# A change to a kernel

A Trainium2 kernel in raw Bass. Each change is traced through the code before it is run; then its result is given, and at the end why.

## The inputs

From the reference program:

~~~python
kernel_name = 'mk_cond_seq_d2_seqx_r4_0ed798'
~~~

The reference program's inputs, by name, type and shape:

~~~text
x: float32 [8, 512, 256]
itok_B_0_15: int32 [8]
itok_B_34_63: int32 [8]
fside_Bx16xSxS_0: float32 [8, 16, 512, 512]
mask_Bx1xSxS_bk0: bool [8, 1, 512, 512]
L0_cond_down_W: float32 [64, 256]
L0_cond_down_b: float32 [64]
L0_cond_up_W: float32 [256, 64]
L0_cond_up_b: float32 [256]
L0_cond_expert_W: float32 [16, 64, 64]
L0_cond_expert_b: float32 [16, 64]
L0_cond_domain_emb: float32 [16, 64]
L0_cond_ln_gamma: float32 [256]
L0_cond_ln_beta: float32 [256]
L1_cond_W_ada: float32 [256, 512]
L1_cond_b_ada: float32 [512]
L1_cond_Wq: float32 [256, 256]
L1_cond_bq: float32 [256]
L1_cond_Wk: float32 [256, 256]
L1_cond_bk: float32 [256]
L1_cond_Wv: float32 [256, 256]
L1_cond_bv: float32 [256]
L1_cond_Wo: float32 [256, 256]
L1_cond_bo: float32 [256]
L1_cond_W1: float32 [256, 1024]
L1_cond_b1: float32 [1024]
L1_cond_W2: float32 [1024, 256]
L1_cond_b2: float32 [256]
L1_cond_g2: float32 [256]
L1_cond_beta2: float32 [256]
~~~

## The kernel

This version passes the check below. Parts that the changes do not touch are left out, as marked.

~~~python
from contextlib import ExitStack
import numpy as np
import concourse.bass as bass
from concourse import mybir
F32 = mybir.dt.float32
BF16 = mybir.dt.bfloat16
I32 = mybir.dt.int32
U8 = mybir.dt.uint8
ALU = mybir.AluOpType
ACT = mybir.ActivationFunctionType
P = 128
B, S, D = 8, 512, 256
H, HD = 16, 16
A, E = 64, 16
F = 1024
EPS = 1e-5
CH = 256
NCH = B * S // CH
CT = D // P
FT = F // P
GH = 4
TI = 32
KT = S // P
LAG = 4
PV_AT, CTXT_AT, CTXN_AT, NORM_AT = 6, 10, 13, 14
MASKED = 1e30
BIG = 3.0e38
K_SLOTS = 5
RUNS = [(0, 3, 1), (48, 3, 2), (96, 2, 0)]
W1_AT = (3, 4, 8, 9, 13, 14, 16, 17)
TANH_AT, GATE_AT = (5, 10, 15, 18), (6, 11, 16, 19)
W2_AT = (19, 20, 21, 26, 27, 28, 29, 30)
SPLIT_Q, SPLIT_K = (3, 4, 8, 10), (14, 15, 17, 18)
GATE = 1.702 / 2
FIRST, LAST = -3, NCH + 2
PRE_CHAIN, QKV_CHAIN, MID_CHAIN, FFN_CHAIN = 5, 6, 1, 4
VEC = {"bq": 0, "bk": 2, "g2": 4, "beta2": 6, "b1": 8, "down_b": 16, "freq": 17}
TWO_PI = 2 * np.pi
# ... lines 39 to 41 left out
MAGIC = 1.5 * 2.0**23
PI_IN = 3.1415925
def stages(i):
    return dict(attn=0 <= i < NCH, prev=1 <= i <= NCH, nxt=0 <= i + 1 < NCH, pre=0 <= i + 3 < NCH,
                qkv=0 <= i + 2 < NCH, mid=0 <= i - 2 < NCH, ffn=0 <= i - 3 < NCH)
def wait(eng, sem, value):
    if isinstance(value, int) and value <= 0:
        return
    eng.wait_ge(sem, value)
def apart(eng):
    eng.nop(nofuse=True)
def each_iteration(eng, body):
    for i in range(FIRST, 3):
        body(i, **stages(i))
    with eng.Fori(3, NCH - 3) as i:
        body(i, **stages(3))
    for i in range(NCH - 3, LAST + 1):
        body(i, **stages(i))
def build(nc, x, t_tok, e_tok, bias, mask, downT, upT, up_b, expertT, expert_be, gamma, beta,
          w_ada, b_ada, wq, wk, wv, bv, wo, bo, w1, w2, b2, vecs, ident_in, out):
    x_v = x.rearrange("(c j p) d -> c p j d", j=2, p=P)
    out_v = out.rearrange("(c j p) d -> c p j d", j=2, p=P)
    bias_v = bias.rearrange("h (q p) k -> h p q k", p=P)
    mask_v = mask.rearrange("b (q p) k -> b p q k", p=P)
    def dram(name, shape, dt):
        return nc.dram_tensor(name, shape, dt, kind="Internal").ap()
# ... lines 68 to 72 left out
    emb_d = dram("emb_rows", (B, 2 * D), F32)
    ew_d = dram("expert_rows", (B, A, A + 1), F32)
    xs_v = xs_d.rearrange("(c j p) d -> c p j d", j=2, p=P)
    ctx_v = ctx_d.rearrange("(c j p) d -> c p j d", j=2, p=P)
    v_v = v_d.rearrange("(c j p) d -> c p j d", j=2, p=P)
    v_b = v_d.rearrange("(b k p) d -> b p k d", k=KT, p=P)
    ctx_b = ctx_d.rearrange("(b k p) d -> b p k d", k=KT, p=P)
    with ExitStack() as ctx:
        def sb(name, shape, dt=F32):
            return ctx.enter_context(nc.sbuf_tensor(name, shape, dt))
        def ps(name):
            return ctx.enter_context(nc.psum_tensor(name, [P, 512], F32))
        def sem(name):
            return ctx.enter_context(nc.semaphore(name))
# ... lines 87 to 116 left out
        xin = sb("xin", [P, 2, D])
# ... lines 118 to 121 left out
        ewx = sb("ewx", [P, A + 1])
        mod = sb("mod", [P, 2 * D])
# ... lines 124 to 127 left out
        vs = sb("vs", [P, 2, D])
        st = sb("st", [P, 2, 6])
# ... lines 130 to 160 left out
        def w1_bank(p):
            return pv if p == 3 else lc
        names = """setup_in up_zero u_zero setup_chain setup_dve setup_act setup_pe idx_ready expert_in setup_store
            mask_in mask_ready masked sc_ready smax probs pt_ready copied_v copied_a pv_done ctxT_ready
            ctxn_tr ctx_norm dve_rinv x_in p_xt a_xt p_down a_gelu p_exp a_h2 p_up d_x1 d_mv0 g_rs0
            mod_in d_mv1 g_rs1 d_xm p_xt1 a_xt1 p_q p_k a_q a_k d_qs d_ks p_v d_v g_xs xs_out qkv_out pre_chain
            pool_pre cx_in p_ct a_ct p_wo d_x2 d_mv2 g_rs2 g_x2b d_hn p_ht a_hT mid_chain pool_mid
            p_w1 a_th d_act p_w2 d_out ffn_chain qkv_chain out_out""".split()
        s = {n: sem(n) for n in names}
# ... lines 170 to 173 left out
        SETUP_LOADS = 20
        STACK_LOADS = 6
        QKV_STORES = 3 + K_SLOTS + 1
        block = ctx.enter_context(nc.Block())
        @block.sync
        def _(sp):
            def wait(eng, sem, value):
                if isinstance(value, int) and value <= 0:
                    return
                eng.wait_ge(sem, value)
                if not isinstance(value, int):
                    apart(eng)
            def load_bias(i, hh):
                wait(sp, s["pt_ready"], TI * i + 4 * hh - 12)
                sp.dma_start(bias_s[:, hh % GH, :, :],
                             bias_v[bass.ds(8 * i + hh, 1)].rearrange("h p q k -> (h p) q k")
                             ).then_inc(bias_in[hh % GH], 16)
            def load_mask(i):
                wait(sp, s["mask_ready"], i)
                sp.dma_start(mask_raw[:, :, :],
                             mask_v[bass.ds(i // 2, 1)].rearrange("b p q k -> (b p) q k")
                             ).then_inc(s["mask_in"], 16)
            def load_stack(i, g):
                head = (i % 2) * 8 + GH * g
                wait(sp, s["sc_ready"], TI * (i - 1) + 16 * (g + 1))
                for row, parts, k0 in RUNS:
                    n = parts * HD
                    qsrc = q_d[bass.ds(i // 2, 1), bass.ds(head, GH), 0:n, :]
                    ksrc = k_d[bass.ds(i // 2, 1), bass.ds(head, GH), k0 * HD:k0 * HD + n, :]
                    sp.dma_start(stq[g][row:row + n], qsrc.rearrange("b h r t -> (b r) h t")
                                 ).then_inc(stack_in[g], 16)
                    sp.dma_start(stk[g][row:row + n], ksrc.rearrange("b h r t -> (b r) h t")
                                 ).then_inc(stack_in[g], 16)
            def load_v(i, g):
                wait(sp, s["pv_done"], 2 * (i - 1) + g + 1)
                col = ((i % 2) * 8 + GH * g) * HD
                sp.dma_start(v_s[g][:, :, 0:GH * HD],
                             v_b[bass.ds(i // 2, 1), :, :, bass.ds(col, GH * HD)].rearrange(
                                 "b p k d -> (b p) k d")).then_inc(v_in[g], 16)
            def store_ctx(i, g):
                wait(sp, s["ctx_norm"], 2 * i + g + 1)
                col = ((i % 2) * 8 + GH * g) * HD
                sp.dma_start(ctx_b[bass.ds(i // 2, 1), :, :, bass.ds(col, GH * HD)].rearrange(
                    "b p k d -> (b p) k d"), cn[g][:, :, :]).then_inc(ctx_out[g], 16)
            def rows(view, c):
                return view[bass.ds(c, 1)].rearrange("c p j d -> (c p) j d")
            loads = [(ident[:, :], ident_in), (down_w[:, :, :], downT.rearrange("(c p) a -> p c a", p=P)),
                     (up_w[0:A, :], upT), (wq_s[:, :, :], wq.rearrange("(c p) n -> p c n", p=P)),
                     (wk_s[:, :, :], wk.rearrange("(c p) n -> p c n", p=P)),
                     (wv_s[:, :, :], wv.rearrange("(c p) n -> p c n", p=P)),
# ... lines 224 to 226 left out
                     (w_ada_s, w_ada.rearrange("(c p) n -> p c n", p=P)),
                     (gamma_r[:, :], gamma.to_broadcast([P, D])), (beta_r[:, :], beta.to_broadcast([P, D])),
                     (bo_r[:, :], bo.to_broadcast([P, D])), (bv_r[:, :], bv.to_broadcast([P, D])),
                     (b2_r[:, :], b2.to_broadcast([P, D])), (vec[:, :], vecs),
# ... lines 231 to 244 left out
            sp.wait_ge(s["setup_dve"], 1)
            sp.dma_start(ew_d.rearrange("b a o -> a b o"), ew_fin).then_inc(s["setup_store"], 16)
            sp.wait_ge(s["setup_dve"], 2)
            sp.dma_start(emb_d, emb_s).then_inc(s["setup_store"], 16)
            sp.wait_ge(s["setup_store"], 32)
            def store_parts(c, dst, slot, part, off):
                sp.dma_start(
                    dst[bass.ds(c // 2, 1), :, slot * HD:(slot + 1) * HD,
                        bass.ds((c % 2) * CH, CH)].rearrange("b h d t -> (b d) h t"),
                    qkb[:, part, off:off + 2 * CH].rearrange("p (m t) -> p m t", m=2)
                ).then_inc(s["qkv_out"], 16)
            def body(i, attn, prev, nxt, pre, qkv, mid, ffn):
                a, c, m, f = i + 3, i + 2, i - 2, i - 3
                if pre:
                    wait(sp, s["d_xm"], a)
                    sp.dma_start(xin[:, :, :], rows(x_v, a)).then_inc(s["x_in"], 16)
                    wait(sp, s["p_exp"], a)
                    wait(sp, s["a_h2"], a)
                    sp.dma_start(ewx[0:A, :], ew_d[bass.ds(a // 2, 1)].rearrange("b a o -> (b a) o")
                                 ).then_inc(s["x_in"], 16)
                    sp.dma_start(mod[:, :], emb_d[bass.ds(a // 2, 1)].to_broadcast([P, 2 * D])
                                 ).then_inc(s["mod_in"], 16)
                if attn:
                    load_stack(i, 1)
                    load_bias(i, 3)
                    load_bias(i, 4)
                if qkv:
                    wait(sp, s["d_v"], c + 1)
                    sp.dma_start(rows(v_v, c), vs[:, :, :]).then_inc(s["qkv_out"], 16)
                if attn:
                    load_v(i, 1)
                if qkv:
                    wait(sp, s["d_qs"], c + 1)
                    for n in range(3):
                        store_parts(c, q_d, n, n, 0)
                if attn:
                    load_bias(i, 5)
                if prev:
                    store_ctx(i - 1, 1)
                if attn:
                    load_bias(i, 6)
                if nxt:
                    load_mask(i + 1)
                if mid:
                    for g in range(2):
                        wait(sp, ctx_out[g], 16 * i if prev else 16 * NCH)
                    wait(sp, s["xs_out"], 16 * (i + 3) if qkv else 16 * NCH)
                    wait(sp, s["p_ct"], m)
                    wait(sp, s["p_ht"], m)
                    sp.dma_start(cin[:, :, :], rows(ctx_v, m)).then_inc(s["cx_in"], 16)
                    sp.dma_start(xsin[:, :, :], rows(xs_v, m)).then_inc(s["cx_in"], 16)
                if qkv:
                    wait(sp, s["d_ks"], c + 1)
                    for n in range(K_SLOTS):
                        store_parts(c, k_d, n, n % 3, 2 * CH)
                if attn:
                    load_bias(i, 7)
                if nxt:
                    wait(sp, s["qkv_out"], 16 * QKV_STORES * (c + 1 if qkv else NCH))
                    load_stack(i + 1, 0)
                    load_bias(i + 1, 0)
                    load_v(i + 1, 0)
                    load_bias(i + 1, 1)
                if pre:
                    wait(sp, s["g_xs"], a + 1)
                    sp.dma_start(rows(xs_v, a), xs[:, :, :]).then_inc(s["xs_out"], 16)
                if attn:
                    store_ctx(i, 0)
                if nxt:
                    load_bias(i + 1, 2)
                if ffn:
                    wait(sp, s["d_out"], f + 1)
                    sp.dma_start(rows(out_v, f), x2b[:, :, :]).then_inc(s["out_out"], 16)
            each_iteration(sp, body)
            sp.wait_ge(s["out_out"], 16 * NCH)
            sp.wait_ge(s["xs_out"], 16 * NCH)
            sp.wait_ge(s["qkv_out"], 16 * QKV_STORES * NCH)
            for g in range(2):
                sp.wait_ge(ctx_out[g], 16 * NCH)
        @block.gpsimd
        def _(pool):
# ... lines 326 to 330 left out
            def mask_head(i, hh, halves=(0, 1)):
                if 0 in halves:
                    pool.wait_ge(bias_in[hh % GH], 16 * (2 * i + hh // GH + 1))
                for half in halves:
                    b = bias_s[:, hh % GH, 2 * half:2 * half + 2, :]
                    pool.tensor_tensor(b, mask_f[:, 2 * half:2 * half + 2, :], b, ALU.subtract
                                       ).then_inc(s["masked"], 1)
            def rsqrt(chain, base, var, dst):
                apart(pool)
                pool.tensor_scalar(dst, var, EPS, 1.0, ALU.add, ALU.mult).then_inc(s[chain], 1)
                pool.wait_ge(s[chain], base)
                return pool.tensor_tensor(dst, dst, powc[:, :], ALU.pow)
            def body(i, attn, prev, nxt, pre, qkv, mid, ffn):
                a, m, f = i + 3, i - 2, i - 3
                if attn:
                    mask_head(i, 1)
                    mask_head(i, 2)
                if ffn:
                    pool.wait_ge(s["d_x2"], f + 1)
                    wait(pool, s["out_out"], 16 * f)
                    pool.tensor_tensor(x2b[:, :, :], x2[:, :, :],
                                       b2_r[:, :].unsqueeze(1).to_broadcast([P, 2, D]), ALU.add
                                       ).then_inc(s["g_x2b"], 1)
                if attn:
                    for hh in range(3, 7):
                        mask_head(i, hh)
                if pre:
                    pool.wait_ge(s["d_mv0"], a + 1)
                    wait(pool, s["d_mv1"], a)
                    rsqrt("pool_pre", 2 * a + 2, mv0[:, :, 1], rs0[:, :]).then_inc(s["g_rs0"], 1)
                if attn:
                    mask_head(i, 7)
                if pre:
                    pool.wait_ge(s["d_mv1"], a + 1)
                    wait(pool, s["d_xm"], a)
                    rsqrt("pool_pre", 2 * a + 3, mv1[:, :, 1], rs1[:, :]).then_inc(s["g_rs1"], 1)
                if nxt:
                    pool.wait_ge(s["mask_in"], 16 * (i + 2))
                    wait(pool, s["masked"], 16 * (i + 1))
                    apart(pool)
                    pool.tensor_scalar(mask_f[:, :, :], mask_raw[:, :, :], MASKED, 0.0, ALU.mult, ALU.add
                                       ).then_inc(s["mask_ready"], 1)
                    pool.wait_ge(s["mask_ready"], i + 2)
                    mask_head(i + 1, 0, (0,))
                if mid:
                    pool.wait_ge(s["d_mv2"], m + 1)
                    wait(pool, s["d_hn"], m)
                    rsqrt("pool_mid", m + 1, mv2[:, :, 1], rs2[:, :]).then_inc(s["g_rs2"], 1)
                if nxt:
                    mask_head(i + 1, 0, (1,))
                if pre:
                    pool.wait_ge(s["d_xm"], a + 1)
                    wait(pool, s["xs_out"], 16 * a)
                    pool.tensor_tensor(xs[:, :, :], xm[:, :, :],
                                       bo_r[:, :].unsqueeze(1).to_broadcast([P, 2, D]), ALU.add
                                       ).then_inc(s["g_xs"], 1)
            each_iteration(pool, body)
        @block.tensor
        def _(pe):
            def transposes(dst, src, done):
                for ct in range(CT):
                    for j in range(2):
                        last = pe.transpose(dst[:, ct * CH + j * P:ct * CH + (j + 1) * P],
                                            src[:, j, ct * P:(ct + 1) * P], ident[:, :])
                last.then_inc(s[done], 1)
# ... lines 396 to 400 left out
            last.then_inc(s["setup_pe"], 1)
            pe.wait_ge(s["setup_dve"], 2)
            pe.wait_ge(s["u_zero"], 5)
            def body(i, attn, prev, nxt, pre, qkv, mid, ffn):
                a, c, m, f = i + 3, i + 2, i - 2, i - 3
                for t in range(TI):
                    if attn:
                        hh, qt = t // 4, t % 4
                        g = hh // GH
                        if t % 16 == 0:
                            pe.wait_ge(stack_in[g], 16 * STACK_LOADS * (i + 1))
                        wait(pe, s["smax"], TI * i + t - 1)
                        pe.matmul(sc[t % 2][:, :], stq[g][:, hh % GH, qt * P:(qt + 1) * P],
                                  stk[g][:, hh % GH, :], start=True, stop=True).then_inc(s["sc_ready"], 1)
                    if qkv and t in (0, 1, 11, 12):
                        w, dst, done = (wq_s, lb, "p_q") if t < 2 else (wk_s, la, "p_k")
                        mt = t if t < 2 else t - 11
                        if t == 0:
                            pe.wait_ge(s["a_xt1"], c + 1)
                            wait(pe, s["d_x2"], m)
                        if t == 11 and not pre and ffn:
                            pe.wait_ge(s["a_hT"], f + 1)
                        for ct in range(CT):
                            last = pe.matmul(dst[:, mt * CH:(mt + 1) * CH], w[:, ct, mt * P:(mt + 1) * P],
                                             xT1[:, ct, :], start=(ct == 0), stop=(ct == CT - 1))
                        if mt == 1:
                            last.then_inc(s[done], 1)
                    if qkv and t in (4, 5):
                        j = t - 4
                        if j == 0:
                            pe.wait_ge(s["a_q"], c + 1)
                        for ct in range(CT):
                            last = pe.matmul(lb[:, j * D:(j + 1) * D], xT1[:, ct, j * P:(j + 1) * P],
                                             wv_s[:, ct, :], start=(ct == 0), stop=(ct == CT - 1))
                        if j == 1:
                            last.then_inc(s["p_v"], 1)
                    if pre and t == 3:
                        pe.wait_ge(s["x_in"], 32 * (a + 1))
                        wait(pe, s["a_hT"], f + 1)
                        transposes(la, xin, "p_xt")
                    if pre and t == 10:
                        pe.wait_ge(s["a_xt"], a + 1)
                        wait(pe, s["d_v"], c + 1)
                        for ct in range(CT):
                            last = pe.matmul(lb[0:A, 0:CH], down_w[:, ct, :], xT[:, ct, :],
                                             start=(ct == 0), stop=(ct == CT - 1))
                        last.then_inc(s["p_down"], 1)
                    if pre and t == 15:
                        pe.wait_ge(s["a_gelu"], a + 1)
                        wait(pe, s["a_k"], c + 1)
                        pe.matmul(la[0:A, 0:CH], ewx[:, 0:A], g_s[:, :], start=True, stop=True
                                  ).then_inc(s["p_exp"], 1)
                    if pre and t == 18:
                        pe.wait_ge(s["a_h2"], a + 1)
                        for j in range(2):
                            last = pe.matmul(lb[:, j * D:(j + 1) * D], h2[:, j * P:(j + 1) * P], up_w[:, :],
                                             start=True, stop=True)
                        last.then_inc(s["p_up"], 1)
                    if pre and t == 28:
                        pe.wait_ge(s["d_xm"], a + 1)
                        transposes(la, xm, "p_xt1")
                    if ffn and t in W1_AT:
                        ft = W1_AT.index(t)
                        bank = w1_bank(ft // 2)
                        if ft == 0:
                            pe.wait_ge(s["a_hT"], f + 1)
                            wait(pe, s["d_out"], f)
                        if ft in (2, 4):
                            pe.wait_ge(s["d_act"], 4 * f + ft // 2)
                        if ft == 6:
                            wait(pe, s["ctx_norm"], 2 * i if prev else 2 * NCH)
                        for ct in range(CT):
                            last = pe.matmul(bank[:, (ft % 2) * CH:(ft % 2 + 1) * CH],
# ... lines 474 to 486 left out
                                last.then_inc(s["p_w2"], 1)
                    if mid and t == 20:
                        pe.wait_ge(s["cx_in"], 32 * (m + 1))
                        if qkv and not pre:
                            pe.wait_ge(s["a_k"], c + 1)
                        transposes(la, cin, "p_ct")
                    if mid and t in (23, 24):
                        j = t - 23
                        if j == 0:
# ... lines 496 to 498 left out
                            elif qkv:
                                pe.wait_ge(s["d_v"], c + 1)
                            else:
                                wait(pe, s["d_x2"], m)
# ... lines 503 to 507 left out
                    if mid and t == 31:
                        pe.wait_ge(s["d_hn"], m + 1)
                        if pre:
                            pe.wait_ge(s["a_xt1"], a + 1)
                        transposes(la, xsin, "p_ht")
                    u = t - LAG
                    if attn if u >= 0 else prev:
                        pe.wait_ge(s["probs"], TI * i + u + 1)
                        wait(pe, s["copied_a" if u % 2 else "copied_v"], 16 * i + u // 2)
                        src = bias_s[:, (u // 4) % GH, u % 4, :]
                        for kt in range(KT):
# ... lines 519 to 546 left out
        def _(act):
# ... lines 548 to 551 left out
            act.wait_ge(s["setup_in"], 16 * SETUP_LOADS)
            act.wait_ge(s["setup_dve"], 2)
            act.wait_ge(s["u_zero"], 5)
            def body(i, attn, prev, nxt, pre, qkv, mid, ffn):
                a, c, m, f = i + 3, i + 2, i - 2, i - 3
                for t in range(TI):
                    if attn:
                        hh, qt = t // 4, t % 4
                        act.wait_ge(s["smax"], TI * i + t + 1)
# ... lines 561 to 564 left out
                    if (attn if u >= 0 else prev) and u % 2 == 1:
                        g = (u % TI) // 16
                        act.wait_ge(s["pt_ready"], TI * i + u + 1)
                        if u % 16 == 1:
                            wait(act, s["pv_done"], 2 * i + g - 1 if u >= 0 else 2 * i - 2)
                        act.copy(pT[g][:, (u // 4) % GH, :, (u % 4) * P:(u % 4 + 1) * P],
                                 tp[1][:, :].rearrange("p (k q) -> p k q", k=KT)).then_inc(s["copied_a"], 1)
# ... lines 572 to 577 left out
                        act.wait_ge(s["p_xt"], a + 1)
                        wait(act, s["p_down"], a)
                        act.copy(xT[:, :, :].rearrange("p c n -> p (c n)"), la[:, :]).then_inc(s["a_xt"], 1)
                    if pre and t == 12:
                        act.wait_ge(s["p_down"], a + 1)
                        act.activation(g_s[0:A, :], lb[0:A, 0:CH], ACT.Gelu,
                                       bias=vec[0:A, VEC["down_b"]:VEC["down_b"] + 1]).then_inc(s["a_gelu"], 1)
                    if pre and t == 16:
                        act.wait_ge(s["p_exp"], a + 1)
                        act.activation(h2[0:A, :], la[0:A, 0:CH], ACT.Identity, bias=ewx[0:A, A:A + 1]
                                       ).then_inc(s["a_h2"], 1)
                    if pre and t == 29:
                        act.wait_ge(s["p_xt1"], a + 1)
                        if qkv:
                            act.wait_ge(s["p_v"], c + 1)
                            act.wait_ge(s["p_k"], c + 1)
                        act.copy(xT1[:, :, :].rearrange("p c n -> p (c n)"), la[:, :]).then_inc(s["a_xt1"], 1)
                    if qkv and t == 2:
                        act.wait_ge(s["p_q"], c + 1)
                        wait(act, s["d_ks"], c)
                        for mt in range(2):
                            last = act.activation(qk[:, mt * CH:(mt + 1) * CH], lb[:, mt * CH:(mt + 1) * CH],
                                                  ACT.Identity, scale=-0.25, bias=nbq[:, mt:mt + 1])
                        last.then_inc(s["a_q"], 1)
                    if qkv and t == 13:
                        act.wait_ge(s["p_k"], c + 1)
                        act.wait_ge(s["d_qs"], c + 1)
                        for mt in range(2):
                            last = act.activation(qk[:, mt * CH:(mt + 1) * CH],
                                                  la[:, mt * CH:(mt + 1) * CH], ACT.Identity,
                                                  bias=vec[:, VEC["bk"] + mt:VEC["bk"] + mt + 1])
                        last.then_inc(s["a_k"], 1)
                    if ffn and t == 0:
                        act.wait_ge(s["p_ht"], f + 1)
                        for ct in range(CT):
                            last = act.activation(hT[:, ct, :], la[:, ct * CH:(ct + 1) * CH], ACT.Identity,
                                                  scale=vec[:, VEC["g2"] + ct:VEC["g2"] + ct + 1],
                                                  bias=vec[:, VEC["beta2"] + ct:VEC["beta2"] + ct + 1])
                        last.then_inc(s["a_hT"], 1)
                    if ffn and t in TANH_AT:
                        p = TANH_AT.index(t)
# ... lines 619 to 629 left out
        def _(dve):
            def link(chain, base, state, ins):
                state[0] += 1
                ins.then_inc(s[chain], 1)
                dve.wait_ge(s[chain], base + state[0])
# ... lines 635 to 690 left out
            su(dve.tensor_tensor(emb_s, lc[0:B, :], ada_r, ALU.add))
            dve.tensor_scalar(emb_s[:, 0:D], emb_s[:, 0:D], 1.0, None, ALU.add).then_inc(s["setup_dve"], 1)
            dve.wait_ge(s["setup_store"], 32)
            def body(i, attn, prev, nxt, pre, qkv, mid, ffn):
                a, c, m, f = i + 3, i + 2, i - 2, i - 3
                counts = dict(pre_chain=0, qkv_chain=0, mid_chain=0, ffn_chain=0)
                bases = dict(pre_chain=PRE_CHAIN * a, qkv_chain=QKV_CHAIN * c, mid_chain=MID_CHAIN * m,
                             ffn_chain=FFN_CHAIN * f)
                def step(chain, ins):
                    counts[chain] += 1
                    ins.then_inc(s[chain], 1)
                def after(chain):
                    dve.wait_ge(s[chain], bases[chain] + counts[chain])
                def row_stats(chain, rows_in, stats):
                    after(chain)
                    for j in range(2):
                        ins = dve.bn_stats(stats[:, j, :], rows_in[:, j, :])
                    step(chain, ins)
                def mean_var(chain, stats, mv, done):
                    after(chain)
                    apart(dve)
                    for j in range(2):
                        last = dve.bn_aggr(mv[:, j, :], stats[:, j, :])
                    last.then_inc(s[done], 1)
                def scaled(dst, rows_in, scalar, op0, other, op1):
                    for j in range(2):
                        last = dve.scalar_tensor_tensor(out=dst[:, j, :], in0=rows_in[:, j, :], scalar=scalar(j),
                                                        in1=other, op0=op0, op1=op1)
                    return last
                def add_rows(dst, psum, rows_in, done):
                    dve.tensor_tensor(dst[:, :, :].rearrange("p j n -> p (j n)"), psum[:, :],
                                      rows_in[:, :, :].rearrange("p j n -> p (j n)"), ALU.add
                                      ).then_inc(s[done], 1)
                def first_of_slot(t):
# ... lines 725 to 735 left out
                                scalar=vec[:, VEC["b1"] + ft:VEC["b1"] + ft + 1],
                                in1=th[:, n * CH:(n + 1) * CH], op0=ALU.add, op1=ALU.mult)
                        last.then_inc(s["d_act"], 1)
                    if pre and t == 20:
                        dve.wait_ge(s["d_x1"], a + 1)
                        row_stats("pre_chain", xin, st)
                    if pre and t == 21:
                        dve.wait_ge(s["d_mv0"], a + 1)
                        step("pre_chain", scaled(xin, xin, lambda j: mv0[:, j, 0:1], ALU.subtract,
                                                 gamma_r[:, :], ALU.mult))
                    if pre and t == 23:
                        row_stats("pre_chain", xin, st)
                    if pre and t == 24:
                        dve.wait_ge(s["d_mv1"], a + 1)
                        dve.wait_ge(s["mod_in"], 16 * (a + 1))
                        step("pre_chain", scaled(xin, xin, lambda j: mv1[:, j, 0:1], ALU.subtract,
                                                 mod[:, 0:D], ALU.mult))
                    if pre and t == 26:
                        dve.wait_ge(s["g_rs1"], a + 1)
                        after("pre_chain")
                        wait(dve, s["p_xt1"], a)
                        wait(dve, s["g_xs"], a)
                        scaled(xm, xin, lambda j: rs1[:, j:j + 1], ALU.mult, mod[:, D:2 * D], ALU.add
                               ).then_inc(s["d_xm"], 1)
                    if mid and t == 27:
                        mean_var("mid_chain", st2, mv2, "d_mv2")
                    if mid and t == 29:
                        dve.wait_ge(s["g_rs2"], m + 1)
                        for j in range(2):
                            last = dve.tensor_scalar(xsin[:, j, :], x2[:, j, :], mv2[:, j, 0:1], rs2[:, j:j + 1],
                                                     ALU.subtract, ALU.mult)
                        last.then_inc(s["d_hn"], 1)
                def last_of_slot(t):
                    if pre and t == 19:
                        dve.wait_ge(s["p_up"], a + 1)
                        add_rows(xin, lb, xin, "d_x1")
                    if pre and t == 20:
                        mean_var("pre_chain", st, mv0, "d_mv0")
                    if pre and t == 22:
                        dve.wait_ge(s["g_rs0"], a + 1)
                        after("pre_chain")
                        step("pre_chain", scaled(xin, xin, lambda j: rs0[:, j:j + 1], ALU.mult,
                                                 beta_r[:, :], ALU.add))
                    if pre and t == 23:
                        mean_var("pre_chain", st, mv1, "d_mv1")
                    if mid and t == 25:
                        dve.wait_ge(s["p_wo"], m + 1)
                        wait(dve, s["g_x2b"], m)
                        add_rows(x2, lb, xsin, "d_x2")
                    if mid and t == 26:
                        dve.wait_ge(s["d_x2"], m + 1)
                        row_stats("mid_chain", x2, st2)
                    if qkv and t == 7:
                        dve.wait_ge(s["p_v"], c + 1)
                        wait(dve, s["qkv_out"], 16 * QKV_STORES * c)
                        dve.tensor_tensor(vs[:, :, :], lb[:, :].rearrange("p (j n) -> p j n", j=2),
                                          bv_r[:, :].unsqueeze(1).to_broadcast([P, 2, D]), ALU.add
                                          ).then_inc(s["d_v"], 1)
                    if qkv and t in SPLIT_Q + SPLIT_K:
                        n = (SPLIT_Q + SPLIT_K).index(t)
                        off = 2 * CH * (n // 4)
                        part = [qkb[:, p, off:off + 2 * CH] for p in range(3)]
                        if n % 4 == 0:
                            dve.wait_ge(s["a_q" if n == 0 else "a_k"], c + 1)
                            wait(dve, s["qkv_out"], 16 * QKV_STORES * c)
                        else:
                            after("qkv_chain")
                        if n % 4 == 0:
                            step("qkv_chain", dve.tensor_copy(part[0], qk[:, :]))
                        elif n % 4 == 1:
                            step("qkv_chain", dve.tensor_tensor(qk[:, :], qk[:, :], part[0], ALU.subtract))
                        elif n % 4 == 2:
                            step("qkv_chain", dve.tensor_copy(part[1], qk[:, :]))
                        else:
                            dve.tensor_tensor(part[2], qk[:, :], part[1], ALU.subtract
                                              ).then_inc(s["d_qs" if n == 3 else "d_ks"], 1)
                    if ffn and t == 31:
                        dve.wait_ge(s["p_w2"], f + 1)
                        dve.wait_ge(s["g_x2b"], f + 1)
                        add_rows(x2b, lc, x2b, "d_out")
                for t in range(TI):
# ... lines 817 to 827 left out
                    if (attn if u >= 0 else prev) and u % 2 == 0:
                        g = (u % TI) // 16
                        dve.wait_ge(s["pt_ready"], TI * i + u + 1)
                        if u % 16 == 0:
                            wait(dve, s["pv_done"], 2 * i + g - 1 if u >= 0 else 2 * i - 2)
                        dve.tensor_copy(pT[g][:, (u // 4) % GH, :, (u % 4) * P:(u % 4 + 1) * P],
                                        tp[0][:, :].rearrange("p (k q) -> p k q", k=KT)).then_inc(s["copied_v"], 1)
# ... lines 835 to 852 left out
def kernel(**inputs):
    import concourse.bacc as bacc
    from concourse.bass_utils import run_bass_kernel_spmd
    def get(name):
        return np.asarray(inputs[name])
    def tiles(v, n):
        return v.reshape(n, P).T
    def by_head(w):
        return w.reshape(-1, 8, 2, HD).transpose(0, 2, 3, 1).reshape(-1, D)
# ... lines 862 to 896 left out
    for name, a in arrays.items():
        a = np.ascontiguousarray(a)
        feed[f"in_{name}"] = a
        aps[name] = nc.dram_tensor(f"in_{name}", a.shape, mybir.dt.from_np(a.dtype), kind="ExternalInput").ap()
    out = nc.dram_tensor("out_rows", (B * S, D), F32, kind="ExternalOutput").ap()
# ... lines 902 to 905 left out
~~~

## The check

Each version is built for the chip and then run in the instruction-level simulator with its race detector on. The run must end, and the outputs must be finite and agree with the reference within bounds. A version can fail by a data race, a semaphore race, a deadlock, NaN or inf, wrong values, a read of memory that it has not written, or a refusal by the build. The simulator fills memory that was never written with NaN and refuses most reads of bytes that still belong to an earlier tile. The race detector takes semaphore waits and drains, with what follows from them, as order. Queue order serves between TensorE's matmuls and transposes, except in the row-tile case below; on another engine it does not order a compute instruction's write after an earlier compute instruction's read, whatever the distance. It also counts as data races, when nothing orders them, two engines on one PSUM bank and 32-partition quadrant, reads included; two matmuls from different row tiles of one tiling mode into one bank and quadrant; and two Pool instructions in which different Q7 cores both read or both write the same 16 partitions, the cores being counted from each operand's start partition. A wait on an engine's compute instruction covers its earlier compute instructions. Most reads of SBUF or PSUM bytes last written under another tensor's name are refused, padding included.

## Change 1, to the kernel above

~~~diff
--- before.py
+++ after.py
@@ -27,10 +27,10 @@
 BIG = 3.0e38
 K_SLOTS = 5
 RUNS = [(0, 3, 1), (48, 3, 2), (96, 2, 0)]
-W1_AT = (3, 4, 8, 9, 13, 14, 16, 17)
-TANH_AT, GATE_AT = (5, 10, 15, 18), (6, 11, 16, 19)
+W1_AT = (3, 4, 8, 9, 13, 14, 16, 18)
+TANH_AT, GATE_AT = (5, 10, 15, 19), (6, 11, 16, 20)
 W2_AT = (19, 20, 21, 26, 27, 28, 29, 30)
-SPLIT_Q, SPLIT_K = (3, 4, 8, 10), (14, 15, 17, 18)
+SPLIT_Q, SPLIT_K = (3, 4, 8, 10), (19, 20, 22, 23)
 GATE = 1.702 / 2
 FIRST, LAST = -3, NCH + 2
 PRE_CHAIN, QKV_CHAIN, MID_CHAIN, FFN_CHAIN = 5, 6, 1, 4
@@ -42,7 +42,7 @@
 MAGIC = 1.5 * 2.0**23
 PI_IN = 3.1415925
 def stages(i):
-    return dict(attn=0 <= i < NCH, prev=1 <= i <= NCH, nxt=0 <= i + 1 < NCH, pre=0 <= i + 3 < NCH,
+    return dict(attn=0 <= i < NCH, prev=1 <= i <= NCH, nxt=0 <= i + 1 < NCH, more=0 <= i + 4 < NCH, pre=0 <= i + 3 < NCH,
                 qkv=0 <= i + 2 < NCH, mid=0 <= i - 2 < NCH, ffn=0 <= i - 3 < NCH)
 def wait(eng, sem, value):
     if isinstance(value, int) and value <= 0:
@@ -53,9 +53,9 @@
 def each_iteration(eng, body):
     for i in range(FIRST, 3):
         body(i, **stages(i))
-    with eng.Fori(3, NCH - 3) as i:
+    with eng.Fori(3, NCH - 4) as i:
         body(i, **stages(3))
-    for i in range(NCH - 3, LAST + 1):
+    for i in range(NCH - 4, LAST + 1):
         body(i, **stages(i))
 def build(nc, x, t_tok, e_tok, bias, mask, downT, upT, up_b, expertT, expert_be, gamma, beta,
           w_ada, b_ada, wq, wk, wv, bv, wo, bo, w1, w2, b2, vecs, ident_in, out):
@@ -163,7 +163,7 @@
         names = """setup_in up_zero u_zero setup_chain setup_dve setup_act setup_pe idx_ready expert_in setup_store
             mask_in mask_ready masked sc_ready smax probs pt_ready copied_v copied_a pv_done ctxT_ready
             ctxn_tr ctx_norm dve_rinv x_in p_xt a_xt p_down a_gelu p_exp a_h2 p_up d_x1 d_mv0 g_rs0
-            mod_in d_mv1 g_rs1 d_xm p_xt1 a_xt1 p_q p_k a_q a_k d_qs d_ks p_v d_v g_xs xs_out qkv_out pre_chain
+            mod_in ew_in d_mv1 g_rs1 d_xm p_xt1 a_xt1 p_q p_k a_q a_k d_qs d_ks p_v d_v g_xs xs_out qkv_out pre_chain
             pool_pre cx_in p_ct a_ct p_wo d_x2 d_mv2 g_rs2 g_x2b d_hn p_ht a_hT mid_chain pool_mid
             p_w1 a_th d_act p_w2 d_out ffn_chain qkv_chain out_out""".split()
         s = {n: sem(n) for n in names}
@@ -217,6 +217,7 @@
                     "b p k d -> (b p) k d"), cn[g][:, :, :]).then_inc(ctx_out[g], 16)
             def rows(view, c):
                 return view[bass.ds(c, 1)].rearrange("c p j d -> (c p) j d")
+            sp.dma_start(xin[:, :, :], x_v[0]).then_inc(s["x_in"], 16)
             loads = [(ident[:, :], ident_in), (down_w[:, :, :], downT.rearrange("(c p) a -> p c a", p=P)),
                      (up_w[0:A, :], upT), (wq_s[:, :, :], wq.rearrange("(c p) n -> p c n", p=P)),
                      (wk_s[:, :, :], wk.rearrange("(c p) n -> p c n", p=P)),
@@ -253,25 +254,22 @@
                         bass.ds((c % 2) * CH, CH)].rearrange("b h d t -> (b d) h t"),
                     qkb[:, part, off:off + 2 * CH].rearrange("p (m t) -> p m t", m=2)
                 ).then_inc(s["qkv_out"], 16)
-            def body(i, attn, prev, nxt, pre, qkv, mid, ffn):
+            def load_x(a):
+                wait(sp, s["d_xm"], a)
+                sp.dma_start(xin[:, :, :], rows(x_v, a)).then_inc(s["x_in"], 16)
+            def load_item(a):
+                wait(sp, s["a_h2"], a)
+                sp.dma_start(ewx[0:A, :], ew_d[bass.ds(a // 2, 1)].rearrange("b a o -> (b a) o")
+                             ).then_inc(s["ew_in"], 16)
+                wait(sp, s["d_xm"], a)
+                sp.dma_start(mod[:, :], emb_d[bass.ds(a // 2, 1)].to_broadcast([P, 2 * D])
+                             ).then_inc(s["mod_in"], 16)
+            def body(i, attn, prev, nxt, more, pre, qkv, mid, ffn):
                 a, c, m, f = i + 3, i + 2, i - 2, i - 3
-                if pre:
-                    wait(sp, s["d_xm"], a)
-                    sp.dma_start(xin[:, :, :], rows(x_v, a)).then_inc(s["x_in"], 16)
-                    wait(sp, s["p_exp"], a)
-                    wait(sp, s["a_h2"], a)
-                    sp.dma_start(ewx[0:A, :], ew_d[bass.ds(a // 2, 1)].rearrange("b a o -> (b a) o")
-                                 ).then_inc(s["x_in"], 16)
-                    sp.dma_start(mod[:, :], emb_d[bass.ds(a // 2, 1)].to_broadcast([P, 2 * D])
-                                 ).then_inc(s["mod_in"], 16)
                 if attn:
                     load_stack(i, 1)
                     load_bias(i, 3)
                     load_bias(i, 4)
-                if qkv:
-                    wait(sp, s["d_v"], c + 1)
-                    sp.dma_start(rows(v_v, c), vs[:, :, :]).then_inc(s["qkv_out"], 16)
-                if attn:
                     load_v(i, 1)
                 if qkv:
                     wait(sp, s["d_qs"], c + 1)
@@ -279,6 +277,9 @@
                         store_parts(c, q_d, n, n, 0)
                 if attn:
                     load_bias(i, 5)
+                if qkv:
+                    wait(sp, s["d_v"], c + 1)
+                    sp.dma_start(rows(v_v, c), vs[:, :, :]).then_inc(s["qkv_out"], 16)
                 if prev:
                     store_ctx(i - 1, 1)
                 if attn:
@@ -293,18 +294,22 @@
                     wait(sp, s["p_ht"], m)
                     sp.dma_start(cin[:, :, :], rows(ctx_v, m)).then_inc(s["cx_in"], 16)
                     sp.dma_start(xsin[:, :, :], rows(xs_v, m)).then_inc(s["cx_in"], 16)
+                if attn:
+                    load_bias(i, 7)
+                if nxt:
+                    load_bias(i + 1, 0)
                 if qkv:
                     wait(sp, s["d_ks"], c + 1)
                     for n in range(K_SLOTS):
                         store_parts(c, k_d, n, n % 3, 2 * CH)
-                if attn:
-                    load_bias(i, 7)
+                if more:
+                    load_x(a + 1)
+                    load_item(a + 1)
                 if nxt:
+                    load_v(i + 1, 0)
+                    load_bias(i + 1, 1)
                     wait(sp, s["qkv_out"], 16 * QKV_STORES * (c + 1 if qkv else NCH))
                     load_stack(i + 1, 0)
-                    load_bias(i + 1, 0)
-                    load_v(i + 1, 0)
-                    load_bias(i + 1, 1)
                 if pre:
                     wait(sp, s["g_xs"], a + 1)
                     sp.dma_start(rows(xs_v, a), xs[:, :, :]).then_inc(s["xs_out"], 16)
@@ -315,6 +320,7 @@
                 if ffn:
                     wait(sp, s["d_out"], f + 1)
                     sp.dma_start(rows(out_v, f), x2b[:, :, :]).then_inc(s["out_out"], 16)
+            load_item(0)
             each_iteration(sp, body)
             sp.wait_ge(s["out_out"], 16 * NCH)
             sp.wait_ge(s["xs_out"], 16 * NCH)
@@ -340,7 +346,7 @@
                 pool.tensor_scalar(dst, var, EPS, 1.0, ALU.add, ALU.mult).then_inc(s[chain], 1)
                 pool.wait_ge(s[chain], base)
                 return pool.tensor_tensor(dst, dst, powc[:, :], ALU.pow)
-            def body(i, attn, prev, nxt, pre, qkv, mid, ffn):
+            def body(i, attn, prev, nxt, more, pre, qkv, mid, ffn):
                 a, m, f = i + 3, i - 2, i - 3
                 if attn:
                     mask_head(i, 1)
@@ -401,7 +407,7 @@
             last.then_inc(s["setup_pe"], 1)
             pe.wait_ge(s["setup_dve"], 2)
             pe.wait_ge(s["u_zero"], 5)
-            def body(i, attn, prev, nxt, pre, qkv, mid, ffn):
+            def body(i, attn, prev, nxt, more, pre, qkv, mid, ffn):
                 a, c, m, f = i + 3, i + 2, i - 2, i - 3
                 for t in range(TI):
                     if attn:
@@ -412,46 +418,51 @@
                         wait(pe, s["smax"], TI * i + t - 1)
                         pe.matmul(sc[t % 2][:, :], stq[g][:, hh % GH, qt * P:(qt + 1) * P],
                                   stk[g][:, hh % GH, :], start=True, stop=True).then_inc(s["sc_ready"], 1)
-                    if qkv and t in (0, 1, 11, 12):
+                    if qkv and t in (0, 1, 15, 16):
                         w, dst, done = (wq_s, lb, "p_q") if t < 2 else (wk_s, la, "p_k")
-                        mt = t if t < 2 else t - 11
+                        mt = t if t < 2 else t - 15
                         if t == 0:
                             pe.wait_ge(s["a_xt1"], c + 1)
                             wait(pe, s["d_x2"], m)
-                        if t == 11 and not pre and ffn:
-                            pe.wait_ge(s["a_hT"], f + 1)
+                        if t == 15:
+                            wait(pe, s["a_h2"], a + 1 if pre else NCH)
+                            if ffn:
+                                pe.wait_ge(s["a_hT"], f + 1)
                         for ct in range(CT):
                             last = pe.matmul(dst[:, mt * CH:(mt + 1) * CH], w[:, ct, mt * P:(mt + 1) * P],
                                              xT1[:, ct, :], start=(ct == 0), stop=(ct == CT - 1))
                         if mt == 1:
                             last.then_inc(s[done], 1)
-                    if qkv and t in (4, 5):
-                        j = t - 4
+                    if qkv and t in (10, 11):
+                        j = t - 10
                         if j == 0:
                             pe.wait_ge(s["a_q"], c + 1)
+                            if pre:
+                                pe.wait_ge(s["a_gelu"], a + 1)
                         for ct in range(CT):
                             last = pe.matmul(lb[:, j * D:(j + 1) * D], xT1[:, ct, j * P:(j + 1) * P],
                                              wv_s[:, ct, :], start=(ct == 0), stop=(ct == CT - 1))
                         if j == 1:
                             last.then_inc(s["p_v"], 1)
                     if pre and t == 3:
-                        pe.wait_ge(s["x_in"], 32 * (a + 1))
+                        pe.wait_ge(s["x_in"], 16 * (a + 1))
                         wait(pe, s["a_hT"], f + 1)
                         transposes(la, xin, "p_xt")
-                    if pre and t == 10:
+                    if pre and t == 7:
                         pe.wait_ge(s["a_xt"], a + 1)
-                        wait(pe, s["d_v"], c + 1)
+                        wait(pe, s["a_q"], c + 1)
                         for ct in range(CT):
                             last = pe.matmul(lb[0:A, 0:CH], down_w[:, ct, :], xT[:, ct, :],
                                              start=(ct == 0), stop=(ct == CT - 1))
                         last.then_inc(s["p_down"], 1)
-                    if pre and t == 15:
+                    if pre and t == 12:
                         pe.wait_ge(s["a_gelu"], a + 1)
-                        wait(pe, s["a_k"], c + 1)
+                        pe.wait_ge(s["ew_in"], 16 * (a + 1))
                         pe.matmul(la[0:A, 0:CH], ewx[:, 0:A], g_s[:, :], start=True, stop=True
                                   ).then_inc(s["p_exp"], 1)
-                    if pre and t == 18:
+                    if pre and t == 17:
                         pe.wait_ge(s["a_h2"], a + 1)
+                        wait(pe, s["d_v"], c + 1)
                         for j in range(2):
                             last = pe.matmul(lb[:, j * D:(j + 1) * D], h2[:, j * P:(j + 1) * P], up_w[:, :],
                                              start=True, stop=True)
@@ -487,7 +498,7 @@
                                 last.then_inc(s["p_w2"], 1)
                     if mid and t == 20:
                         pe.wait_ge(s["cx_in"], 32 * (m + 1))
-                        if qkv and not pre:
+                        if qkv:
                             pe.wait_ge(s["a_k"], c + 1)
                         transposes(la, cin, "p_ct")
                     if mid and t in (23, 24):
@@ -552,7 +563,7 @@
             act.wait_ge(s["setup_in"], 16 * SETUP_LOADS)
             act.wait_ge(s["setup_dve"], 2)
             act.wait_ge(s["u_zero"], 5)
-            def body(i, attn, prev, nxt, pre, qkv, mid, ffn):
+            def body(i, attn, prev, nxt, more, pre, qkv, mid, ffn):
                 a, c, m, f = i + 3, i + 2, i - 2, i - 3
                 for t in range(TI):
                     if attn:
@@ -578,11 +589,11 @@
                         act.wait_ge(s["p_xt"], a + 1)
                         wait(act, s["p_down"], a)
                         act.copy(xT[:, :, :].rearrange("p c n -> p (c n)"), la[:, :]).then_inc(s["a_xt"], 1)
-                    if pre and t == 12:
+                    if pre and t == 8:
                         act.wait_ge(s["p_down"], a + 1)
                         act.activation(g_s[0:A, :], lb[0:A, 0:CH], ACT.Gelu,
                                        bias=vec[0:A, VEC["down_b"]:VEC["down_b"] + 1]).then_inc(s["a_gelu"], 1)
-                    if pre and t == 16:
+                    if pre and t == 13:
                         act.wait_ge(s["p_exp"], a + 1)
                         act.activation(h2[0:A, :], la[0:A, 0:CH], ACT.Identity, bias=ewx[0:A, A:A + 1]
                                        ).then_inc(s["a_h2"], 1)
@@ -599,7 +610,7 @@
                             last = act.activation(qk[:, mt * CH:(mt + 1) * CH], lb[:, mt * CH:(mt + 1) * CH],
                                                   ACT.Identity, scale=-0.25, bias=nbq[:, mt:mt + 1])
                         last.then_inc(s["a_q"], 1)
-                    if qkv and t == 13:
+                    if qkv and t == 17:
                         act.wait_ge(s["p_k"], c + 1)
                         act.wait_ge(s["d_qs"], c + 1)
                         for mt in range(2):
@@ -691,7 +702,7 @@
             su(dve.tensor_tensor(emb_s, lc[0:B, :], ada_r, ALU.add))
             dve.tensor_scalar(emb_s[:, 0:D], emb_s[:, 0:D], 1.0, None, ALU.add).then_inc(s["setup_dve"], 1)
             dve.wait_ge(s["setup_store"], 32)
-            def body(i, attn, prev, nxt, pre, qkv, mid, ffn):
+            def body(i, attn, prev, nxt, more, pre, qkv, mid, ffn):
                 a, c, m, f = i + 3, i + 2, i - 2, i - 3
                 counts = dict(pre_chain=0, qkv_chain=0, mid_chain=0, ffn_chain=0)
                 bases = dict(pre_chain=PRE_CHAIN * a, qkv_chain=QKV_CHAIN * c, mid_chain=MID_CHAIN * m,
@@ -736,21 +747,21 @@
                                 scalar=vec[:, VEC["b1"] + ft:VEC["b1"] + ft + 1],
                                 in1=th[:, n * CH:(n + 1) * CH], op0=ALU.add, op1=ALU.mult)
                         last.then_inc(s["d_act"], 1)
-                    if pre and t == 20:
+                    if pre and t == 19:
                         dve.wait_ge(s["d_x1"], a + 1)
                         row_stats("pre_chain", xin, st)
-                    if pre and t == 21:
+                    if pre and t == 20:
                         dve.wait_ge(s["d_mv0"], a + 1)
                         step("pre_chain", scaled(xin, xin, lambda j: mv0[:, j, 0:1], ALU.subtract,
                                                  gamma_r[:, :], ALU.mult))
+                    if pre and t == 22:
+                        row_stats("pre_chain", xin, st)
                     if pre and t == 23:
-                        row_stats("pre_chain", xin, st)
-                    if pre and t == 24:
                         dve.wait_ge(s["d_mv1"], a + 1)
                         dve.wait_ge(s["mod_in"], 16 * (a + 1))
                         step("pre_chain", scaled(xin, xin, lambda j: mv1[:, j, 0:1], ALU.subtract,
                                                  mod[:, 0:D], ALU.mult))
-                    if pre and t == 26:
+                    if pre and t == 25:
                         dve.wait_ge(s["g_rs1"], a + 1)
                         after("pre_chain")
                         wait(dve, s["p_xt1"], a)
@@ -766,17 +777,17 @@
                                                      ALU.subtract, ALU.mult)
                         last.then_inc(s["d_hn"], 1)
                 def last_of_slot(t):
-                    if pre and t == 19:
+                    if pre and t == 18:
                         dve.wait_ge(s["p_up"], a + 1)
                         add_rows(xin, lb, xin, "d_x1")
-                    if pre and t == 20:
+                    if pre and t == 19:
                         mean_var("pre_chain", st, mv0, "d_mv0")
-                    if pre and t == 22:
+                    if pre and t == 21:
                         dve.wait_ge(s["g_rs0"], a + 1)
                         after("pre_chain")
                         step("pre_chain", scaled(xin, xin, lambda j: rs0[:, j:j + 1], ALU.mult,
                                                  beta_r[:, :], ALU.add))
-                    if pre and t == 23:
+                    if pre and t == 22:
                         mean_var("pre_chain", st, mv1, "d_mv1")
                     if mid and t == 25:
                         dve.wait_ge(s["p_wo"], m + 1)
@@ -785,7 +796,7 @@
                     if mid and t == 26:
                         dve.wait_ge(s["d_x2"], m + 1)
                         row_stats("mid_chain", x2, st2)
-                    if qkv and t == 7:
+                    if qkv and t == 12:
                         dve.wait_ge(s["p_v"], c + 1)
                         wait(dve, s["qkv_out"], 16 * QKV_STORES * c)
                         dve.tensor_tensor(vs[:, :, :], lb[:, :].rearrange("p (j n) -> p j n", j=2),
~~~

### Trace

1. Hunks in order.
 - Slot tables: W1 and TANH/GATE last entries shift by one; `SPLIT_K` moves to (19, 20, 22, 23).
 - `stages` gains `more`; the `Fori` ends at NCH - 4.
 - New semaphore `ew_in`.
 - SP: an early `xin` load, then `load_x` and `load_item`, with `load_item(0)` before the loop. In the body, the `vs` store, `load_bias(i, 7)`, `load_bias(i + 1, 0)`, `load_v(i + 1, 0)`, `load_bias(i + 1, 1)` and `load_v(i, 1)` change place.
 - Pool: signature only.
 - PE: K projection to t = 15, 16; V to 10, 11; down to 7; expert to 12; up to 17; the waits on `la` and `lb` are rewritten.
 - ACT: gelu to 8, h2 to 13, the K copy to 17.
 - DVE: the LayerNorm chain is one slot earlier; `d_v` to 12.

2. Loop bounds. NCH = 8*512/256 = 16. Python trips are -3..2, the Fori covers 3..11, then 12..18. `more` is true for i = -3..11, so a+1 = 1..15 are loaded, and item 0 comes from the early load and `load_item(0)`. Inside the Fori `stages(3)` gives more = True, and 11+4 = 15 is valid. All five printed bodies accept `more`. Counts: `x_in` gets 16 per item, matching `pe.wait_ge(s["x_in"], 16 * (a + 1))`.

3. Can the reload of `xin`, `ewx` or `mod` overwrite live data? `load_x(a+1)` waits for `d_xm` >= a+1, whose instruction is the last reader of `xin`. PE's read of `xin` precedes `p_up`, which DVE waited for. `ewx` waits for `a_h2` >= a+1, which follows `p_exp`, so both readers are done. `mod` waits for `d_xm`, its last reader. Each semaphore has one DMA in flight, since every reload follows a wait that the consumer passed. `load_item(0)` sits after `sp.wait_ge(s["setup_store"], 32)`. These close.

4. Bank `lb` in a full trip: Q at t = 0, 1, read by ACT (`a_q`); down at 7 waits for `a_q`; gelu reads; V at 10 waits for `a_gelu`; DVE reads (`d_v`); up at 17 waits for `d_v`; DVE reads at 18. For i = -3, c+1 = 0 skips two waits, but no Q or V exists then, and `a_h2` covers gelu. Part of the later `p_wo` wait is left out. The visible `elif qkv` waits for `d_v`, still the last reader there.

5. Bank `la`: `p_xt` at 3 waits for `a_hT`; expert at 12 waits for `a_gelu`, which lies after the `a_xt` copy because PE at 7 waited for `a_xt` itself. K at 15 waits for `a_h2`, and for `a_hT` where ffn. `p_ct` at 20 waits for `a_k`. For i = -2..1 there is no `p_ct`; does `p_xt1` at 28 then overwrite K before ACT reads it? It waits for `d_xm`, issued by DVE at 25, after DVE at 19 waited for `a_k`. That closes it. The slot of the `a_xt` copy on ACT is left out, so nothing is concluded from it.

6. DVE split chain: `SPLIT_K` keeps three chained steps, so six `qkv_chain` increments per item remain. ACT's K copy waits for `d_qs`, incremented at slot 10. `qk` is then reused only after `wait(act, s["d_ks"], c)`. `qkb` and `vs` overwrites still wait for `qkv_out` >= 144*c, QKV_STORES being 3+5+1 = 9.

7. Could SP's new order deadlock? `load_bias(i, 6)` now follows the `d_v` wait (DVE slot 12), and head 6 is first needed at t = 24. Pool's g_rs0 sits after mask 6, and DVE needs it at 21. The load needs `pt_ready` +12, about PE t = 16. `load_bias(i, 7)` precedes the `d_ks` wait, so Pool can pass mask 7 and give `g_rs1` for slot 25. `load_bias(i + 1, 0)` needs `pt_ready` 32*i+20, PE t = 23, with nothing there depending on it. `d_xm`, `pv_done` 2i+1 and `pt_ready` +24 are all reached without the next stack. No cycle is seen.

8. The moved `load_v(i + 1, 0)`. Before, it followed `wait(sp, s["qkv_out"], 16 * QKV_STORES * (c + 1 if qkv else NCH))`. Now that wait comes after it. What orders the V rows in DRAM? The writer is `sp.dma_start(rows(v_v, c), vs[:, :, :]).then_inc(s["qkv_out"], 16)`, into chunk c of `v_d`. The reader takes `v_b[bass.ds((i+1) // 2, 1), ...]`: all 512 rows of a batch, which is chunks 2*((i+1)//2) and the next.

9. Trip i = -1: c = 1, nxt is true. The store writes chunk 1 (rows 256..511). Then `load_v(0, 0)` reads batch 0, rows 0..511, columns 0..63. Its own wait is `pv_done` >= 2*(-1)+0+1 = -1, skipped. Between them SP waits only for `d_ks`, then `a_h2` and `d_xm` for item 2's successor loads. These are compute events; none follows the completion of the V store. DVE waits only for `qkv_out` >= 144*c = 144 in this trip, which covers chunk 0, not chunk 1.

10. Does sharing the SP queue order the two DMAs? The Trainium skill's DMA page states that two DMAs through the same engine are not ordered, a later read may see stale data, and the completion semaphore is the available order. The `qkv_out` >= 288 wait is issued after the load, so it cannot help. At every odd i with qkv the `qkv_out` wait for chunk c likewise comes after the load: at i = 3, c = 5, the read is of batch 2, chunks 4 and 5; at i = 13, c = 15, batch 7. For even i, e.g. i = 0, the read is batch 0, complete under the earlier trip's wait, so even trips are not exposed.

11. The neighbouring moves are safe: `load_stack(i + 1, 0)`, which reads `q_d` and `k_d`, still follows the `qkv_out` wait; the bias loads read only the input; `load_v(i, 1)` for i = 0 comes after the previous trip's wait.

12. Weighing: PSUM banks, `xin`, `mod`, `ewx` and the queue order close. The V load before the `qkv_out` wait is an unordered DRAM write and read, on every schedule, first at i = -1. Values may well come out right if the store lands early, but nothing orders the pair. The forecast is a data race on `v_d`.

Verdict before the run: it fails with a data race (chance of passing: 4 in 100).

### Result

The version failed with a data race.

~~~text
RaceCondition: Single-core race (core 0)
READ(v_rows) without proper synchronization with prior op WRITE(v_rows) that updates qkv_out to 208, but this READ only waited on qkv_out >= 144. Both are SDMA packets (numbered per (queue, engine) ring, over the whole run, in the order their producers registered them): prior is packets on HWDGE queue of SP (qSPDynamicHW) engines 0,1,2,3,4,5,6,7,8,9,10,11,12,13,14,15 (#61 on engine 0); current is packets on HWDGE queue of SP (qSPDynamicHW) engines 0,1,2,3,4,5,6,7,8,9,10,11,12,13,14,15 (#72 on engine 0): same ring (engine 0), but no packet from #61 up to (not including) #72 carries DMB, and a b [cut]
Prior Instruction I-268 :  SP DMACopy wait:S[d_v]>=2 out=[dt.float32@v_rows_set+65536:[[256, 128], [32768, 2], [1, 256]]] in=[dt.float32@vs_set:[[512, 128], [256, 2], [1, 256]]] queue=qSPDynamicHW mode=Copy oob_is_err=True cce_op=AluOpType.bypass single_packet=False ant_dge_precooked=True  update:S[qkv_out]+=16
Current Instruction I-283 :  SP DMACopy out=[dt.float32@v_s0_set:[[320, 128], [80, 4], [1, 64]]] in=[dt.float32@v_rows_set:[[256, 128], [32768, 4], [1, 64]]] queue=qSPDynamicHW mode=Copy oob_is_err=True cce_op=AluOpType.bypass single_packet=False ant_dge_precooked=True  update:S[v_in0]+=16
~~~

## Trying a fix

Steps 8 to 10 found it. WRITE I-268 is chunk 1's V store (offset 65536), raising `qkv_out` to 144 + 48 + 16 = 208; READ I-283 is `load_v(0, 0)`, covered only to 144. Moving it behind the wait for 288 supplies the order; `load_bias(i + 1, 1)` can stay early.

~~~diff
--- before.py
+++ after.py
@@ -307,8 +307,8 @@
                     load_item(a + 1)
                 if nxt:
-                    load_v(i + 1, 0)
                     load_bias(i + 1, 1)
                     wait(sp, s["qkv_out"], 16 * QKV_STORES * (c + 1 if qkv else NCH))
                     load_stack(i + 1, 0)
+                    load_v(i + 1, 0)
                 if pre:
                     wait(sp, s["g_xs"], a + 1)
~~~

Every V load for group 0 now follows completion of all nine stores of chunk c, and the group 1 load comes in the next trip. No count changes. The wait needs only stores SP has already issued, and `pv_done` 2i+1 does not need the next stack, so no deadlock is expected. The remaining risk is a second fault in the many moved slots or left-out bank waits, since the first run stopped at an early trip. Chance of passing: 80 in 100.

The patched version passed the check.

The passing run confirms that placing `load_v(i + 1, 0)` behind the `qkv_out` wait cures the race, and that no second fault shows in the check; it was not run on a chip. The patch gives up only the early V load. On even trips, such as i = 0, the batch was already complete, so there the order is more than needed. Placing the load directly after the wait, before `load_stack(i + 1, 0)`, is another place, untested.

## Why change 1 failed

The deciding rule is on the Trainium skill's DMA page: DMAs on one engine and queue are not ordered against an earlier write, so a dependent read has to follow a wait for the full completion count. Before change 1, `load_v(i + 1, 0)` stood after the `qkv_out` wait, which covered all nine stores of each chunk in the batch. On a chip the early load could read stale V rows (not run).

The trace in hindsight. Steps 8 to 10 decided it, and they hold: the load before the wait, the trip i = -1, and the rule that one queue does not order a read after an earlier write.

Step 4 left part of the `p_wo` wait unseen, step 5 the slot of the `a_xt` copy, and step 7 argued queue order with parts of the bodies unprinted. The patched version keeps the rest of change 1 and passed, so for the check those doubts, and the `xin`, `ewx` and `mod` reloads of step 3, are settled.

To carry over. When a DRAM load is moved up within a DMA queue, list the stores to the same DRAM rows and check that a completion wait covering their full count still precedes the load; the shared queue does not order them.
